# A change to a kernel

A Trainium2 kernel in raw Bass. Each change is traced through the code before it is run; then its result is given, and at the end why.

## The inputs

The reference program's inputs, by name, type and shape:

~~~text
x: float32 [6250, 256]
src: int32 [100000]
dst: int32 [100000]
L0_gnn_w0: float32 [256, 256]
L0_gnn_w1: float32 [256, 256]
L0_mix_Wq: float32 [256, 256]
L0_mix_Wkv: float32 [512, 256]
L0_mix_Wproj: float32 [256, 256]
L0_mix_bproj: float32 [256]
L0_ffn_W_gat: float32 [256, 16]
L0_ffn_att_src: float32 [4, 4]
L0_ffn_att_dst: float32 [4, 4]
L0_ffn_b_gat: float32 [16]
L0_ffn_ln_gamma: float32 [16]
L0_ffn_ln_beta: float32 [16]
L0_ffn_W1: float32 [4, 256, 512]
L0_ffn_b1: float32 [4, 512]
L0_ffn_W2: float32 [4, 512, 256]
L0_ffn_b2: float32 [4, 256]
L0_ffn_edge_index: int32 [2, 131072]
~~~

## The kernel

This version passes the check below. Parts that the changes do not touch are left out, as marked.

~~~python
from contextlib import ExitStack
import concourse.bass as bass
from concourse import mybir
F32, I32, I16, F16, BF16, U16 = (mybir.dt.float32, mybir.dt.int32, mybir.dt.int16, mybir.dt.float16,
                                 mybir.dt.bfloat16, mybir.dt.uint16)
DVE, PE = mybir.EngineType.DVE, mybir.EngineType.PE
ALU, ACT, AX = mybir.AluOpType, mybir.ActivationFunctionType, mybir.AxisListType
P = 128
BANK = 512
N, D = 6250, 256
NB = -(-N // P)
TAIL = N - (NB - 1) * P
NPAD = NB * P
C = D // P
HEAD = 32
EPS = 1e-5
NE, F = 4, 512
FC = F // P
GH, GC = 4, 4
HW = GH * GC
ROW = HW + GH
G = 16
# ... lines 23 to 28 stand in the diff
        self.E = edges
        self.turns = turns
        self.per_turn = 2 * -(-edges // (2 * P * turns))
        self.T = self.per_turn * turns
        most = (edges + NB * (P - 1)) // P
        self.NT = -(-most // G) * G
        self.chunks = [(a, min(BANK, self.NT - a)) for a in range(0, self.NT, BANK)]
        self.full = edges // self.T
        self.rest = edges - self.full * self.T
# ... lines 38 to 43 stand in the diff
        self.tensor, self.words, self.at = tensor, words, 0
    def take(self, n, dtype=F32):
        words = n if dtype in (F32, I32) else -(-n // 2)
        a = self.at
        self.at += words
        assert self.at <= self.words, (self.at, self.words)
        ap = self.tensor[:, a:a + words]
        return ap if dtype is F32 else ap.bitcast(dtype)[:, 0:n]
class Steps:
    def __init__(self, eng, sem):
        self.eng, self.sem, self.base, self.k, self.turn = eng, sem, 0, 0, None
    def value(self):
        return self.base + self.k if self.turn is None else self.turn + (self.base + self.k)
    def did(self, ins):
        ins.then_inc(self.sem, 1)
        self.k += 1
    def settle(self):
        self.eng.wait_ge(self.sem, self.value())
    def do(self, ins):
        self.did(ins)
        self.settle()
    def enter(self, i, per_turn):
        self.base, self.k, self.turn = self.base + self.k, 0, i * per_turn
    def leave(self, turns, per_turn):
        assert self.k == per_turn, (self.k, per_turn)
        self.base, self.k, self.turn = self.base + turns * per_turn, 0, None
def layer(nc, io):
    ctx = ExitStack()
    with ctx:
        sem_names = []
        def sem(name):
            sem_names.append(name)
            return ctx.enter_context(nc.semaphore(name))
        def sb(name, cols, dtype=F32, rows=P):
            return ctx.enter_context(nc.sbuf_tensor(name, [rows, cols], dtype))
        msg_d = nc.dram_tensor("messages", (NPAD, D), F32, kind="Internal").ap()
        q_d = nc.dram_tensor("q_t", (P, C * NPAD), F32, kind="Internal").ap()
        xt_d = nc.dram_tensor("x2n_t", (P, C * NPAD), F32, kind="Internal").ap()
        row_d = nc.dram_tensor("gat_rows", (NPAD, ROW), F32, kind="Internal").ap()
        q_dv = q_d.rearrange("p (c n) -> p c n", c=C)
        xt_dv = xt_d.rearrange("p (c n) -> p c n", c=C)
        x_sb = sb("x_sb", NB * D)
        sort_words = 3 * TM + TM // 2 + NTM + TM + (3 * (CONV.T + GAT.T)) // 2 + 2 * (CONV.T + GAT.T)
        arena_words = max(NB * D + sort_words, GAT.NT * ROW)
        arena_t = sb("arena", arena_words)
# ... lines 89 to 99 left out
        rows_all = arena_t[:, 0:GAT.NT * ROW]
        ffn = Carve(arena_t, arena_words)
        w1 = ffn.take(C * NE * F)
        w2 = ffn.take(NE * FC * D)
        xt3 = ffn.take(2 * C * P)
        hT = ffn.take(2 * F)
        outb = ffn.take(D)
        b2_row = ffn.take(NE * D)[0:1, :]
        idx = {CONV: sb("conv_idx", CONV.NT + G, I32), GAT: sb("gat_idx", GAT.NT + G, I32)}
        dlo = {CONV: sb("conv_dlo", CONV.NT + G, F16), GAT: sb("gat_dlo", GAT.NT + G, F16)}
        conv_at = sb("conv_at", CONV.NT + 1, I16, 1)
# ... lines 111 to 117 stand in the diff
        iota_p = sb("iota_p", P, F16)
        iota_b = sb("iota_b", 64)
        zero16 = sb("zero16", P, F16)
        ident = sb("ident", P)
        ident_b = sb("ident_b", P, BF16)
        ident_big = sb("ident_big", P, BF16)
        ones = sb("ones", P)
        ones16 = sb("ones16", 1, F16)
        before = sb("before", P)
        headmask = sb("headmask", P)
        cnt, off, til, cumt, base, totf = (sb(n, NB) for n in ("cnt", "off", "til", "cumt", "base", "totf"))
# ... lines 129 to 134 left out
        shared_words = 6416
        shared_t = sb("shared", shared_words)
# ... lines 137 to 139 left out
        cpw = ph.take(C * D)
        bp_row = ph.take(D)[0:1, :]
        cv = Carve(shared_t, shared_words)
        cv.at = ph.at
        w_wk = ph.take(C * 512)
        w_kv = ph.take(C * 512)
        w_q = ph.take(C * D)
        w_p = ph.take(C * D)
        xnT, kexp, vv, qq, msgb = (ph.take(D) for _ in range(5))
        cbt = ph.take(C * P)
        rows = cv.take(G * D)
# ... lines 151 to 177 stand in the diff
        const_ready = sem("const_ready")
        edges_in = {CONV: sem("conv_edges_in"), GAT: sem("gat_edges_in")}
        pads_set = {CONV: sem("conv_pads_set"), GAT: sem("gat_pads_set")}
        x_in, w_in, wg_in, ffn_in, small_in = (sem(n) for n in ("x_in", "w_in", "wg_in", "ffn_in", "small_in"))
        x_pad = sem("x_pad")
        dve_step, act_step, marks = sem("dve_step"), sem("act_step"), sem("marks")
        sorts = {}
        for g, nm in ((CONV, "conv"), (GAT, "gat")):
            sorts[g] = {k: sem(f"{nm}_{k}") for k in
                        ("unpacked", "counted", "prefix", "based", "basecol", "compared", "blocks",
                         "block_known", "onehots", "puts", "placed", "sorted")}
        var_ready, std_ready = [sem("var1"), sem("var2")], [sem("std1"), sem("std2")]
        xn_ready, xt_psum, xt_ready = sem("xn_ready"), sem("xt_psum"), sem("xt_ready")
        kv_psum, w_psum, q_psum = sem("kv_psum"), sem("w_psum"), sem("q_psum")
        kexp_ready, v_ready, k_ready, qexp_ready, q_ready = (sem(n) for n in (
            "kexp_ready", "v_ready", "k_ready", "qexp_ready", "q_ready"))
        msg_ready, msg_stored, msg_free, q_stored, q_free = (sem(n) for n in (
            "msg_ready", "msg_stored", "msg_free", "q_stored", "q_free"))
        ctx_used, ctx_done = sem("ctx_used"), sem("ctx_done")
        ctx_masked, cp_psum, cp_ready = sem("ctx_masked"), sem("cp_psum"), sem("cp_ready")
        q_back, den_psum, qn_ready, at_psum, at_added = (sem(n) for n in (
            "q_back", "den_psum", "qn_ready", "at_psum", "at_added"))
        conv_staged = sem("conv_staged")
# ... lines 201 to 208 stand in the diff
            "gat_kept", "gat_noh", "max_psum", "max_taken"))
        dm_ready = sem("dm_ready")
        oh_ready, ohT_psum, ohT_ready, dm_psum, z_ready, ee_ready, m_ready, sum_done = (sem(n) for n in (
            "oh_ready", "ohT_psum", "ohT_ready", "dm_psum", "z_ready", "ee_ready", "m_ready", "sum_done"))
        self_e, gate_z, gate_e, gvar, gstd, gates_ready = (sem(n) for n in (
            "self_e", "gate_z", "gate_e", "gvar", "gstd", "gates_ready"))
        xt3_in = [sem("xt3_in0"), sem("xt3_in1")]
        hid_psum, hid_ready, y_psum, y_taken, out_free, out_stored = (sem(n) for n in (
            "hid_psum", "hid_ready", "y_psum", "y_taken", "out_free", "out_stored"))
        block = ctx.enter_context(nc.Block())
        def hold(eng, s, value):
            eng.wait_ge(s, value)
            eng.sem_inc(marks, 1)
        def columns(engine, row, at, n, most):
            return nc.values_load_multi_w_load_instructions(
                row[0:1, bass.ds(at, n)], engines=[engine], min_val=0, max_val=most,
                skip_runtime_bounds_check_because="they are columns of blocks, below the last block by construction")[1]
        dm_most = (NB - 1) * 2 * GH
        sum_most = (NB - 1) * ROW + BANK - PER_BANK * ROW
        @block.sync
        def _(sp):
            def load_edges(g):
                t, s = io["edges"][g]
                for dst, src in ((tg, t), (sr, s)):
                    sp.dma_start(dst[0:g.full, 0:g.T],
                                 src[0:g.full * g.T].rearrange("(p t) -> p t", t=g.T)).then_inc(edges_in[g], 16)
# ... lines 235 to 248 left out
            for dst, src in ((w_kv, "WkvT"), (w_q, "WqT"), (w_p, "WprojT")):
                sp.dma_start(dst.rearrange("p (c n) -> p c n", c=C), io[src].rearrange(chunked, p=P)).then_inc(w_in, 16)
            sp.dma_start(bp_row[:], io["bproj"].rearrange("(a n) -> a n", a=1)).then_inc(w_in, 16)
            sp.dma_start(b1_col[:], io["b1T"]).then_inc(small_in, 16)
            for k, name in enumerate(("att_src", "att_dst", "b_gat", "gamma", "beta")):
                src = io[name].rearrange("(a n) -> a n", a=1).broadcast_to((P, HW))
                sp.dma_start(smalls[:, k * HW:(k + 1) * HW], src).then_inc(small_in, 16)
            sp.wait_ge(pads_set[GAT], 2)
            load_edges(GAT)
            sp.sem_inc(msg_free, 1)
            sp.sem_inc(q_free, 1)
            with sp.Fori(0, NB) as t:
                hold(sp, msg_ready, t + 2)
                sp.dma_start(msg_d[bass.ds(t * P, P), :], msgb).then_inc(msg_stored, 16)
                hold(sp, q_ready, t + 2)
                sp.dma_start(q_dv[:, :, bass.ds(t * P, P)], qq.rearrange("p (c n) -> p c n", c=C)).then_inc(q_stored, 16)
                hold(sp, msg_stored, t * 16 + 16)
                sp.sem_inc(msg_free, 1)
                hold(sp, q_stored, t * 16 + 16)
                sp.sem_inc(q_free, 1)
            with sp.Fori(0, NB) as t:
                hold(sp, qn_ready, t + 1)
                sp.dma_start(qexp.rearrange("p (c n) -> p c n", c=C), q_dv[:, :, bass.ds(t * P, P)]).then_inc(q_back, 16)
# ... lines 272 to 286 stand in the diff
            x3 = xt3.rearrange("p (b c n) -> p b c n", b=2, c=C)
            sp.dma_start(x3[:, 0], xt_dv[:, :, 0:P]).then_inc(xt3_in[0], 16)
            sp.sem_inc(out_free, 1)
            with sp.Fori(0, NB // 2) as u:
                for k in range(2):
                    hold(sp, hid_psum, u * (2 * NE) + (k * NE + 1))
                    sp.dma_start(x3[:, 1 - k], xt_dv[:, :, bass.ds(u * (2 * P) + (k + 1) * P, P)]).then_inc(xt3_in[1 - k], 16)
                    hold(sp, y_taken, u * (2 * NE) + (k * NE + NE + 2))
                    sp.dma_start(io["out"][bass.ds(u * (2 * P) + k * P, P), :], outb).then_inc(out_stored, 16)
                    hold(sp, out_stored, u * 32 + (k + 1) * 16)
                    sp.sem_inc(out_free, 1)
            sp.wait_ge(y_taken, NB * NE + 2)
# ... lines 299 to 301 left out
        def _(pool):
# ... lines 303 to 320 left out
            gp.tensor_copy(ident_b[:], ident[:]).then_inc(const_ready, 1)
            gp.tensor_scalar(ident_big[:], ident[:], BIG, None, ALU.mult).then_inc(const_ready, 1)
# ... lines 323 to 326 left out
            for g in (CONV, GAT):
                gp.memset(idx[g][:], 0).then_inc(const_ready, 1)
                gp.memset(dlo[g][:], -1.0).then_inc(const_ready, 1)
# ... lines 330 to 346 left out
        def _(dve):
            V = nc.vector
            st = Steps(dve, dve_step)
# ... lines 350 to 416 left out
            def place_column(g, n, k):
# ... lines 418 to 420 left out
                V.tensor_scalar(slot1h[k % RING][:, 0:g.NT], iota_t[:, 0:g.NT], shi[g][:, col], None,
                                ALU.is_equal).then_inc(s["onehots"], 1)
                V.tensor_scalar(lo1h[k % RING][:], iota_p[:], slo[g][:, col], None, ALU.is_equal
                                ).then_inc(s["onehots"], 1)
            def take_sorted(g):
                s = sorts[g]
                dve.wait_ge(s["placed"], g.T + RING + 1)
# ... lines 428 to 435 left out
            def layernorm_stats(n):
# ... lines 437 to 450 left out
                V.tensor_tensor(var[:], st2[:], st1[:], ALU.add).then_inc(var_ready[n], 1)
                dve.wait_ge(std_ready[n], 1)
                do(V.reciprocal(rstd[:], st2[:]))
            def normalise(out, t):
                return V.tensor_scalar(out, nodes(x_sb, t), mean[:, bass.ds(t, 1)], rstd[:, bass.ds(t, 1)],
                                       ALU.subtract, ALU.mult)
# ... lines 457 to 469 left out
            normalise(xn, 0).then_inc(xn_ready, 1)
            def elu_parts(t, last=False):
                if not last:
                    dve.wait_ge(xt_psum, t + 1)
                    normalise(xn, t + 1).then_inc(xn_ready, 1)
# ... lines 475 to 481 left out
                V.scalar_tensor_tensor(kk, ps[:, 5, 0:D], 0.0, kexp, ALU.max, ALU.add).then_inc(k_ready, 1)
# ... lines 483 to 486 left out
                V.scalar_tensor_tensor(qq, ps[:, 7, 0:D], 0.0, qexp, ALU.max, ALU.add).then_inc(q_ready, 1)
# ... lines 488 to 502 left out
            dve.sem_inc(qn_ready, 1)
# ... lines 504 to 515 left out
            dve.sem_inc(conv_added, RING - 1)
            dve.sem_inc(at_added, 1)
            def conv_onehot(i, k):
                dve.wait_ge(conv_psum, i * G + (k + 1))
                V.tensor_scalar(oh1[k % RING], iota_p[:], dlo[CONV][:, bass.ds(i * G + k, 1)], None,
                                ALU.is_equal).then_inc(conv_oh, 1)
            def conv_add(i, k, at):
                dst = acc[:, bass.ds(at, D)]
                dve.wait_ge(conv_psum, i * G + (k + 1 + RING))
                dve.wait_ge(conv_added, i * G + (k + RING))
                V.tensor_tensor(dst, dst, ps[:, 4 + k % RING, 0:D], ALU.add).then_inc(conv_added, 1)
            def conv_turn(i, attention):
                ats = columns(DVE, conv_at, i * G, G, (NB - 1) * D)
                sorted_ = 0
                for k in range(G):
# ... lines 531 to 535 left out
                    if attention and k == 6:
# ... lines 537 to 540 left out
                        V.tensor_tensor(kk, qexp, xn, ALU.mult).then_inc(qn_ready, 1)
                    if attention and k == 14:
                        dve.wait_ge(at_psum, i + 1)
                        V.tensor_tensor(nodes(x_sb, i), nodes(x_sb, i), ps[:, 3, 0:D], ALU.add).then_inc(at_added, 1)
            conv_onehot(0, 0)
            conv_onehot(0, 1)
            with dve.Fori(0, NB) as i:
                st.enter(i, 2)
                conv_turn(i, True)
            st.leave(NB, 2)
            with dve.Fori(NB, GAT.turns) as i:
                conv_turn(i, False)
            last_at = columns(DVE, conv_at, CONV.NT, 1, (NB - 1) * D)
            conv_add(0, CONV.NT - 1, last_at[0])
            dve.wait_ge(conv_added, CONV.NT + RING)
            dve.wait_ge(at_added, NB + 1)
            V.scalar_tensor_tensor(x_sb[:], acc, 0.0, x_sb[:], ALU.max, ALU.add).then_inc(x2_ready, 1)
# ... lines 558 to 567 stand in the diff
                do(V.tensor_copy(hr[:, a:b, 0:HW], ps[:, q, 0:(b - a) * HW].rearrange("p (t r) -> p t r", r=HW)))
            dve.wait_ge(small_in, 16 * 6)
            tmp3 = ad_tmp.rearrange("p (t r) -> p t r", r=HW)
            tmp4 = ad_tmp.rearrange("p (t h c) -> p t h c", h=GH, c=GC)
            dm2 = dm.rearrange("p (t r) -> p t r", r=2 * GH)
            def param(k):
                return smalls[:, k * HW:(k + 1) * HW].rearrange("p (a r) -> p a r", a=1).broadcast_to((P, NB, HW))
            for k, dst in ((0, hr[:, :, HW:ROW]), (1, dm2[:, :, 0:GH])):
                do(V.tensor_tensor(tmp3, hr[:, :, 0:HW], param(k), ALU.mult))
# ... lines 577 to 600 stand in the diff
            do(V.tensor_tensor(t4, hr[:, :, HW:ROW], dm2[:, :, 0:GH], ALU.add))
# ... lines 602 to 634 stand in the diff
            do(V.tensor_tensor(tmp4, hr[:, :, 0:HW].rearrange("p t (h c) -> p t h c", h=GH), spread(es3), ALU.mult))
            for q, (a, b) in enumerate(((0, PER_BANK), (PER_BANK, NB))):
                sums = ps[:, q, 0:(b - a) * ROW].rearrange("p (t r) -> p t r", r=ROW)
                do(V.tensor_tensor(tmp3[:, a:b], tmp3[:, a:b], sums[:, :, 0:HW], ALU.add))
                do(V.tensor_tensor(den3[:, a:b], es3[:, a:b], sums[:, :, HW:ROW], ALU.add))
            do(V.tensor_scalar(den, den, 1e-16, None, ALU.add))
            do(V.reciprocal(den, den))
            do(V.tensor_tensor(tmp4, tmp4, spread(den3), ALU.mult))
            do(V.tensor_tensor(tmp3, tmp3, param(2), ALU.add))
            def per_node(ap):
                return ap.rearrange("p (t a) -> p t a", a=1).broadcast_to((P, NB, HW))
# ... lines 646 to 651 left out
            V.tensor_scalar(st2[:], st2[:], 1 / HW, EPS, ALU.mult, ALU.add).then_inc(gvar, 1)
# ... lines 653 to 677 left out
            dve.sem_inc(y_taken, 2)
            with dve.Fori(0, NB) as t:
                hold(dve, out_free, t + 1)
                for e in range(NE):
                    dve.wait_ge(y_psum, t * NE + (e + 3))
                    if e:
                        dve.wait_ge(y_taken, t * NE + (e + 2))
                    V.scalar_tensor_tensor(outb, ps[:, 6 + e % 2, 0:D], gate[:, bass.ds(t * NE + e, 1)],
                                           outb if e else nodes(x_sb, t), ALU.mult, ALU.add).then_inc(y_taken, 1)
        @block.scalar
        def _(act):
            A = nc.scalar.activation
            def std(n):
                act.wait_ge(var_ready[n], 1)
                A(st2[:], var[:], ACT.Sqrt).then_inc(std_ready[n], 1)
            std(0)
            def take_xt(at_least):
                act.wait_ge(xt_psum, at_least)
                A(xnT, ps[:, 3, 0:D], ACT.Copy).then_inc(xt_ready, 1)
            take_xt(1)
            def take_block(t, last=False):
                act.wait_ge(kv_psum, t + 1)
                act.wait_ge(ctx_used, t + 1)
                A(kexp, ps[:, 5, 0:D], ACT.Exp).then_inc(kexp_ready, 1)
                A(vv, ps[:, 5, D:2 * D], ACT.Copy).then_inc(v_ready, 1)
# ... lines 703 to 705 left out
                A(msgb, ps[:, 4, D:2 * D], ACT.Copy).then_inc(msg_ready, 1)
                act.wait_ge(q_psum, t + 1)
                A(qexp, ps[:, 7, 0:D], ACT.Exp).then_inc(qexp_ready, 1)
# ... lines 709 to 713 left out
            def scale_column(g, n, k):
# ... lines 715 to 718 left out
                A(put_lo[k % RING][:], lo1h[k % RING][:], ACT.Copy, scale=lo[g][:, col]).then_inc(s["puts"], 1)
# ... lines 720 to 723 left out
            act.wait_ge(q_stored, 16 * NB)
            act.wait_ge(sorts[CONV]["sorted"], 1)
            def stage(st_, g, h, at, staged):
                A(st_[:, h * HALF:(h + 1) * HALF], idx[g][:, bass.ds(at, HALF)], ACT.Copy).then_inc(staged, 1)
            for h in range(2):
                stage(st_conv, CONV, h, h * HALF, conv_staged)
            with act.Fori(0, GAT.turns) as i:
                for k in range(GAT.per_turn):
                    scale_column(GAT, i * GAT.per_turn, k)
                    for h in range(2):
                        if k == (h + 1) * GAT.per_turn // 2 - 1:
# ... lines 735 to 744 stand in the diff
            rg3 = rg.rearrange("p (j r) -> p j r", r=ROW)
            sb3 = sbf.rearrange("p (j h) -> p j h", h=GH)
            with act.Fori(0, GAT.NT // G) as i:
                for h in range(2):
                    for k in range(h * HALF, (h + 1) * HALF):
                        hold(act, gat_in[k], i * 16 + 16)
                    w = HALF * ROW
                    A(rows_all[:, bass.ds(i * (G * ROW) + h * w, w)], rg[:, h * w:(h + 1) * w], ACT.Copy)
                    act.wait_ge(max_psum, i * G + (h + 1) * HALF)
                    A(sb3[:, h * HALF:(h + 1) * HALF, :], rg3[:, h * HALF:(h + 1) * HALF, HW:ROW],
                      ACT.Copy).then_inc(gat_kept, 1)
# ... lines 756 to 766 stand in the diff
            A(eself, eself, ACT.Exp).then_inc(gate_e, 1)
            act.wait_ge(small_in, 16 * 6)
            with act.Fori(0, NB) as t:
                for e in range(NE):
                    act.wait_ge(hid_psum, t * NE + (e + 1))
                    act.wait_ge(y_psum, t * NE + (e + 1))
                    for c in range(FC):
                        ins = A(hT[:, (e % 2) * F + c * P:(e % 2) * F + (c + 1) * P],
                                ps[:, 4 + e % 2, c * P:(c + 1) * P], ACT.Gelu, bias=b1_col[:, e * FC + c:e * FC + c + 1])
                    ins.then_inc(hid_ready, 1)
# ... lines 777 to 785 stand in the diff
                    ins = M(out, left[c], right[c], start=(c == 0), stop=(c == C - 1))
                return ins
            def cut(ap, w):
                return [ap[:, c * w:(c + 1) * w] for c in range(C)]
            def sort_offsets(g):
                s = sorts[g]
                pe.wait_ge(s["counted"], 1)
                M(ps[:, 2, 0:NB], before[:], cnt[:], start=True, stop=True)
                M(ps[:, 2, 64:64 + NB], ones[:], cnt[:], start=True, stop=True).then_inc(s["prefix"], 1)
                pe.wait_ge(s["based"], 1)
                M(ps[0:NB, 2, 128:129], base[0:1, :], ones[0:1, 0:1], start=True, stop=True).then_inc(s["basecol"], 1)
                pe.wait_ge(s["compared"], 1)
                for q, (a, w) in enumerate(g.chunks):
                    ins = M(ps[0:1, 3 + q, 0:w], ones16[0:NB, 0:1], cmpb[0:NB, a:a + w], start=True, stop=True)
                ins.then_inc(s["blocks"], 1)
            def clear(bank, w):
                return M(ps[:, bank, 0:w], zero16[:], iota_t[:, 0:w], start=True, stop=False, skip_group_check=True)
            def sort_begin(g):
                pe.sem_inc(sorts[g]["placed"], RING)
                for q, (a, w) in enumerate(g.chunks):
                    clear(q, w)
            def place_column(g, n, k):
                s = sorts[g]
                pe.wait_ge(s["puts"], n + (k + 1))
                for put in (put_hi[k % RING], put_lo[k % RING]):
                    for q, (a, w) in enumerate(g.chunks):
                        ins = M(ps[:, q, 0:w], put[:], slot1h[k % RING][:, a:a + w], start=False, stop=False,
                                skip_group_check=True)
                ins.then_inc(s["placed"], 1)
            def sort_end(g):
                M(ps[:, 0, 0:1], zero16[:], iota_t[:, 0:1], start=False, stop=True,
                  skip_group_check=True).then_inc(sorts[g]["placed"], 1)
# ... lines 818 to 822 left out
            pe.sem_inc(ctx_used, 1)
            pe.wait_ge(xn_ready, 1)
            transposed(xn).then_inc(xt_psum, 1)
            def project(t, rows_, last=False):
                pe.wait_ge(xt_ready, t + 1)
                chunks(ps[:, 5, :], cut(xnT, P), cut(w_kv, 512)).then_inc(kv_psum, 1)
                pe.wait_ge(msg_ready, t + 1)
                chunks(ps[:, 4, :], cut(xnT, P), cut(w_wk, 512)).then_inc(w_psum, 1)
                pe.wait_ge(q_ready, t + 1)
                for o in range(C):
                    ins = chunks(ps[:, 7, o * P:(o + 1) * P],
                                 [w_q[:, c * D + o * P:c * D + (o + 1) * P] for c in range(C)], cut(xnT, P))
                ins.then_inc(q_psum, 1)
# ... lines 836 to 840 left out
                for c in range(C):
                    one = slice(c * P, (c + 1) * P)
                    M(ps[:, 6, c * P:(c + 1) * P], vv[0:rows_, one], kk[0:rows_, one], start=False, stop=last,
                      skip_group_check=True)
                    ins = M(ps[:, 6, 256 + c:257 + c], kk[0:rows_, one], ones[0:rows_, 0:1], start=False, stop=last,
                            skip_group_check=True)
                ins.then_inc(ctx_used, 1)
            pe.sem_inc(msg_ready, 1)
            pe.sem_inc(q_ready, 1)
# ... lines 850 to 853 left out
            pe.sem_inc(ctx_done, 1)
# ... lines 855 to 857 left out
            M(ps[:, 7, 0:D], cbt[:, P:2 * P], w_p[:, D:2 * D], start=True, stop=True).then_inc(cp_psum, 1)
# ... lines 859 to 866 left out
            M(ps[:, 4 + RING - 1, 0:D], zero16[:], iota_t[:, 0:D], start=True, stop=True).then_inc(conv_psum, 1)
            pe.wait_ge(conv_psum, 1)
            pe.sem_inc(conv_psum, RING - 1)
            def conv_turn(i, attention):
                sorted_ = 0
                for k in range(G):
# ... lines 873 to 877 left out
                    if attention and k == 1:
                        pe.wait_ge(q_back, i * 16 + 16)
                        pe.wait_ge(at_added, i + 1)
                        for c in range(C):
                            ins = M(ps[:, 3, c * P:(c + 1) * P], ks[:, c * P:(c + 1) * P],
                                    qexp[:, c * P:(c + 1) * P], start=True, stop=True)
                        ins.then_inc(den_psum, 1)
                    if attention and k == 9:
# ... lines 886 to 888 left out
                              stop=False)
                        M(ps[:, 3, 0:D], ones[0:1, :], bp_row[:], start=False, stop=True).then_inc(at_psum, 1)
                    while sorted_ < GAT.per_turn * (k + 1) // G:
                        place_column(GAT, i * GAT.per_turn, sorted_)
                        sorted_ += 1
            with pe.Fori(0, NB) as i:
                conv_turn(i, True)
            with pe.Fori(NB, GAT.turns) as i:
                conv_turn(i, False)
            sort_end(GAT)
# ... lines 899 to 911 stand in the diff
            pe.sem_inc(max_psum, G)
            four = ident_big[:].rearrange("p (a n) -> p a n", a=1).broadcast_to((P, GH, P))
            with pe.Fori(0, GAT.NT // G) as i:
                for k in range(G):
                    bank = 4 + k % 4
                    pe.wait_ge(gat_noh, i * G + (k + 1))
                    pe.wait_ge(max_taken, i * (2 * G) + (2 * k + 1))
                    if k % HALF == 0:
                        pe.wait_ge(gat_kept, i * 2 + (k // HALF + 1))
                    M(ps[:, bank, :].rearrange("p (h n) -> p h n", h=GH), nohb[k % 4], four, start=True, stop=False)
                    for h in range(GH):
                        s1 = sbf[:, k * GH + h:k * GH + h + 1].broadcast_to((P, P))
# ... lines 924 to 963 stand in the diff
            def hidden(e, par):
                for f in range(FC):
                    at = e * F + f * P
                    ins = chunks(ps[:, 4 + e % 2, f * P:(f + 1) * P],
                                 [w1[:, c * NE * F + at:c * NE * F + at + P] for c in range(C)],
                                 [x3[:, par, c, :] for c in range(C)])
                ins.then_inc(hid_psum, 1)
            def outputs(e, n):
                pe.wait_ge(hid_ready, n + 1)
                pe.wait_ge(y_taken, n + 1)
# ... lines 974 to 996 left out
def kernel(x, src, dst, L0_gnn_w0, L0_gnn_w1, L0_mix_Wq, L0_mix_Wkv, L0_mix_Wproj, L0_mix_bproj, L0_ffn_W_gat,
# ... lines 998 to 1016 left out
    for name, a in arrays.items():
        io[name] = nc.dram_tensor(f"in_{name}", a.shape, mybir.dt.from_np(a.dtype), kind="ExternalInput").ap()
    io["out"] = nc.dram_tensor("out", (N, D), F32, kind="ExternalOutput").ap()
# ... lines 1020 to 1023 left out
~~~

## The check

Each version is built for the chip and then run in the instruction-level simulator with its race detector on. The run must end, and the outputs must be finite and agree with the reference within bounds. A version can fail by a data race, a semaphore race, a deadlock, NaN or inf, wrong values, a read of memory that it has not written, or a refusal by the build. The simulator fills memory that was never written with NaN and refuses most reads of bytes that still belong to an earlier tile.

## Change 1, to the kernel above

~~~diff
--- before.py
+++ after.py
@@ -23,6 +23,7 @@
 BIG = 1e30
 HALF = 8
 RING = 4
+OH_RING = 6
 PER_BANK = 25
 class Graph:
     def __init__(self, edges, turns):
@@ -38,6 +39,8 @@
 CONSTS = 9 + 2 + P // HEAD + 4
 CONV = Graph(100000, NB)
 GAT = Graph(131072, CONV.NT // G)
+HALVES = GAT.NT // HALF
+PASS2_TURNS = (HALVES - 3 - 2) // OH_RING
 TM, NTM = max(CONV.T, GAT.T), max(CONV.NT, GAT.NT)
 class Carve:
     def __init__(self, tensor, words):
@@ -111,7 +114,10 @@
         dm_at = sb("dm_at", GAT.NT, I16, 1)
         sum_at = sb("sum_at", GAT.NT, I16, 1)
         iota_t = sb("iota_t", NTM, F16)
-        slot1h = [sb(f"slot1h{k}", NTM, F16) for k in range(RING)]
+        slot_words = RING * -(-NTM // 2)
+        slot_t = sb("slot1h", slot_words)
+        slots_ = Carve(slot_t, slot_words)
+        slot1h = [slots_.take(NTM, F16) for _ in range(RING)]
         lo1h = [sb(f"lo1h{k}", P, F16) for k in range(RING)]
         put_hi = [sb(f"put_hi{k}", P, F16) for k in range(RING)]
         put_lo = [sb(f"put_lo{k}", P, F16) for k in range(RING)]
@@ -151,27 +157,30 @@
         oh1 = [cv.take(P) for _ in range(RING)]
         st_conv = cv.take(G, I32)
         ga = Carve(shared_t, shared_words)
-        w_g = ga.take(C * HW)
-        xn2, xnT2 = ga.take(D), ga.take(D)
         hrow = ga.take(NB * ROW)
         ad_tmp = ga.take(NB * HW)
         dm = ga.take(NB * 2 * GH)
-        rg = ga.take(G * ROW)
         st_gat = ga.take(G, I32)
-        sbf = ga.take(G * GH, BF16)
-        nohb = [ga.take(P, BF16) for _ in range(4)]
-        mx = ga.take(4 * GH)
-        ga_one = Carve(arena_t, arena_words)
-        ga_one.at = GAT.NT * ROW
-        ohf = [ga_one.take(HALF * P) for _ in range(2)]
-        ohT = ga_one.take(HALF * P)
-        zz, ee = ga.take(HALF * GH), ga.take(HALF * GH)
-        msg = ga.take(HALF * ROW)
         den = ga.take(NB * GH)
         eself = ga.take(NB * GH)
+        gate = ga.take(NB * NE)
+        g2 = Carve(shared_t, shared_words)
+        g2.at = ga.at
+        w_g = ga.take(C * HW)
+        xn2, xnT2 = ([ga.take(D) for _ in range(2)] for _ in range(2))
+        rg = ga.take(G * ROW)
+        sbf = ga.take(G * GH, BF16)
+        nohb = [ga.take(P, BF16) for _ in range(RING)]
+        mx = ga.take(RING * GH)
+        zz, ee = ([g2.take(HALF * GH) for _ in range(2)] for _ in range(2))
+        msg = [g2.take(HALF * ROW) for _ in range(2)]
+        past = Carve(arena_t, arena_words)
+        past.at = GAT.NT * ROW
+        over_slots = Carve(slot_t, slot_words)
+        ohf = [past.take(HALF * P) for _ in range(3)] + [g2.take(HALF * P) for _ in range(OH_RING - 3)]
+        ohT = [over_slots.take(HALF * P) for _ in range(2)]
         b1_col = sb("b1_col", NE * FC)
         smalls = sb("smalls", 5 * HW)
-        gate = ga.take(NB * NE)
         ps = ctx.enter_context(nc.psum_tensor("ps", [P, 8, BANK], F32))
         def nodes(ap, t, w=D):
             return ap[:, bass.ds(t * w, w)]
@@ -201,8 +210,9 @@
         row_in = [sem(f"row_in{k}") for k in range(G)]
         conv_oh, conv_psum, conv_added = sem("conv_oh"), sem("conv_psum"), sem("conv_added")
         x2_ready = sem("x2_ready")
-        xn2_ready, xt2_psum, xt2_ready, xt2_stored, xt2_free, h_psum = (sem(n) for n in (
-            "xn2_ready", "xt2_psum", "xt2_ready", "xt2_stored", "xt2_free", "h_psum"))
+        xn2_ready, xt2_psum, xt2_ready, xt2_free, h_psum = (sem(n) for n in (
+            "xn2_ready", "xt2_psum", "xt2_ready", "xt2_free", "h_psum"))
+        xt2_stored = [sem("xt2_stored0"), sem("xt2_stored1")]
         hrow_ready, hrow_stored = sem("hrow_ready"), sem("hrow_stored")
         gat_staged, gat_in = sem("gat_staged"), [sem(f"gat_in{k}") for k in range(G)]
         gat_kept, gat_noh, max_psum, max_taken = (sem(n) for n in (
@@ -272,15 +282,22 @@
                 hold(sp, q_back, t * 16 + 16)
             sp.wait_ge(x2_ready, 1)
             sp.dma_start(w_g.rearrange("p (c n) -> p c n", c=C), io["W_gat"].rearrange(chunked, p=P)).then_inc(wg_in, 16)
-            sp.sem_inc(xt2_free, 1)
-            with sp.Fori(0, NB) as t:
+            sp.sem_inc(xt2_free, 2)
+            def store_xt2(t, k, u):
                 hold(sp, xt2_ready, t + 1)
-                sp.dma_start(xt_dv[:, :, bass.ds(t * P, P)], xnT2.rearrange("p (c n) -> p c n", c=C)).then_inc(xt2_stored, 16)
-                hold(sp, xt2_stored, t * 16 + 16)
-                sp.sem_inc(xt2_free, 1)
+                sp.dma_start(xt_dv[:, :, bass.ds(t * P, P)],
+                             xnT2[k].rearrange("p (c n) -> p c n", c=C)).then_inc(xt2_stored[k], 16)
+            with sp.Fori(0, NB // 2) as u:
+                for k in range(2):
+                    store_xt2(u * 2 + k, k, u)
+                for k in range(2):
+                    hold(sp, xt2_stored[k], u * 16 + 16)
+                    sp.sem_inc(xt2_free, 1)
+            store_xt2(NB - 1, 0, NB // 2)
+            sp.wait_ge(xt2_stored[0], 16 * (NB // 2 + 1))
             sp.wait_ge(hrow_ready, 1)
             sp.dma_start(row_d.rearrange("(t p) r -> p t r", p=P), hrow.rearrange("p (t r) -> p t r", r=ROW)).then_inc(hrow_stored, 16)
-            sp.wait_ge(m_ready, GAT.NT // HALF)
+            sp.wait_ge(m_ready, -(-ffn.at // (HALF * ROW)))
             sp.dma_start(w1.rearrange("p (c n) -> p c n", c=C), io["W1"].rearrange(chunked, p=P)).then_inc(ffn_in, 16)
             sp.dma_start(w2.rearrange("p (c n) -> p c n", c=NE * FC), io["W2"].rearrange(chunked, p=P)).then_inc(ffn_in, 16)
             sp.dma_start(b2_row[:], io["b2"].rearrange("e n -> (e n)").rearrange("(a n) -> a n", a=1)).then_inc(ffn_in, 16)
@@ -558,10 +575,14 @@
             take_sorted(GAT)
             dve.wait_ge(x2_ready, 1)
             layernorm_stats(1)
-            with dve.Fori(0, NB) as t:
+            def normalise_x2(t, k):
                 dve.wait_ge(xt2_psum, t + 1)
-                normalise(xn2, t).then_inc(xn2_ready, 1)
-            dve.wait_ge(h_psum, NB)
+                normalise(xn2[k], t).then_inc(xn2_ready, 1)
+            with dve.Fori(0, NB // 2) as u:
+                for k in range(2):
+                    normalise_x2(u * 2 + k, k)
+            normalise_x2(NB - 1, 0)
+            dve.wait_ge(h_psum, NB + 2)
             hr = hrow.rearrange("p (t r) -> p t r", r=ROW)
             split = BANK // HW
             for q, (a, b) in enumerate(((0, split), (split, NB))):
@@ -577,24 +598,24 @@
                 do(V.tensor_reduce(dst, tmp4, AX.X, ALU.add))
             V.tensor_copy(dm2[:, :, GH:], hr[:, :, HW:ROW]).then_inc(hrow_ready, 1)
             dve.wait_ge(hrow_ready, 1)
-            dve.sem_inc(max_taken, 8)
+            dve.sem_inc(max_taken, 2 * RING)
+            def not_target(at, k):
+                V.tensor_scalar(nohb[k % RING], iota_p[:], dlo[GAT][:, bass.ds(at, 1)], 1.0,
+                                ALU.is_equal, ALU.subtract).then_inc(gat_noh, 1)
+            for k in range(RING):
+                not_target(k, k)
             with dve.Fori(0, GAT.NT // G) as i:
                 ats = columns(DVE, dm_at, i * G, G, dm_most)
-                for k in range(G + 1):
-                    if k < G:
-                        dve.wait_ge(max_psum, i * G + (k + G - 3))
-                        V.tensor_scalar(nohb[k % 4], iota_p[:], dlo[GAT][:, bass.ds(i * G + k, 1)], 1.0,
-                                        ALU.is_equal, ALU.subtract).then_inc(gat_noh, 1)
-                    if k:
-                        j = k - 1
-                        m4 = mx[:, (j % 4) * GH:(j % 4 + 1) * GH]
-                        dst = dm[:, bass.ds(ats[j] + GH, GH)]
-                        dve.wait_ge(max_psum, i * G + (j + 1 + G))
-                        V.tensor_reduce(m4, ps[:, 4 + j % 4, :].rearrange("p (h e) -> p h e", h=GH), AX.X,
-                                        ALU.max).then_inc(max_taken, 1)
-                        dve.wait_ge(max_taken, i * (2 * G) + (2 * j + 9))
-                        V.tensor_tensor(dst, dst, m4, ALU.max).then_inc(max_taken, 1)
-            dve.wait_ge(max_taken, 2 * GAT.NT + 8)
+                for k in range(G):
+                    m4 = mx[:, (k % RING) * GH:(k % RING + 1) * GH]
+                    dst = dm[:, bass.ds(ats[k] + GH, GH)]
+                    dve.wait_ge(max_psum, i * G + (k + 1 + G))
+                    V.tensor_reduce(m4, ps[:, 4 + k % RING, :].rearrange("p (h e) -> p h e", h=GH), AX.X,
+                                    ALU.max).then_inc(max_taken, 1)
+                    not_target(i * G + (k + RING), k)
+                    dve.wait_ge(max_taken, i * (2 * G) + (2 * k + 1 + 2 * RING))
+                    V.tensor_tensor(dst, dst, m4, ALU.max).then_inc(max_taken, 1)
+            dve.wait_ge(max_taken, 2 * GAT.NT + 2 * RING)
             t4 = ad_tmp[:, 0:NB * GH].rearrange("p (t h) -> p t h", h=GH)
             do(V.tensor_tensor(t4, dm2[:, :, GH:], dm2[:, :, 0:GH], ALU.add))
             do(V.scalar_tensor_tensor(dm2[:, :, GH:], t4, 0.2, t4, ALU.mult, ALU.max))
@@ -602,33 +623,51 @@
             do(V.scalar_tensor_tensor(t4, t4, 0.2, t4, ALU.mult, ALU.max))
             V.tensor_tensor(t4, t4, dm2[:, :, GH:], ALU.subtract).then_inc(dm_ready, 1)
             dve.wait_ge(self_e, 1)
-            z3, e3 = (a.rearrange("p (j h) -> p j h", h=GH) for a in (zz, ee))
-            mg = msg.rearrange("p (j r) -> p j r", r=ROW)
-            mg4 = mg[:, :, 0:HW].rearrange("p j (h c) -> p j h c", h=GH)
-            dmp = ps[:, 6, 0:HALF * 2 * GH].rearrange("p (j r) -> p j r", r=2 * GH)
-            def onehots(par, first):
+            z3, e3 = ([a.rearrange("p (j h) -> p j h", h=GH) for a in b] for b in (zz, ee))
+            mg = [a.rearrange("p (j r) -> p j r", r=ROW) for a in msg]
+            dmp = [ps[:, 6 + k, 0:HALF * 2 * GH].rearrange("p (j r) -> p j r", r=2 * GH) for k in range(2)]
+            def onehots(b, at):
                 for k in range(HALF):
-                    V.tensor_scalar(ohf[par][:, k * P:(k + 1) * P], iota_p[:], dlo[GAT][:, bass.ds(first + k, 1)],
-                                    None, ALU.is_equal).then_inc(oh_ready, 1)
-            onehots(0, 0)
-            with dve.Fori(0, GAT.NT // G) as i:
-                st.enter(i, 6)
-                for b in range(2):
-                    dve.wait_ge(sum_done, i * 2 + (b + 1))
-                    onehots(1 - b, i * G + (b + 1) * HALF)
-                    row3 = rows_all[:, bass.ds(i * (G * ROW) + b * HALF * ROW, HALF * ROW)].rearrange(
-                        "p (j r) -> p j r", r=ROW)
-                    dve.wait_ge(dm_psum, i * 2 + (b + 1))
-                    do(V.tensor_tensor(z3, row3[:, :, HW:ROW], dmp[:, :, 0:GH], ALU.add))
-                    do(V.scalar_tensor_tensor(z3, z3, 0.2, z3, ALU.mult, ALU.max))
-                    V.tensor_tensor(z3, z3, dmp[:, :, GH:], ALU.subtract).then_inc(z_ready, 1)
-                    dve.wait_ge(ee_ready, i * 2 + (b + 1))
-                    do(V.tensor_copy(mg[:, :, HW:ROW], e3))
-                    V.tensor_tensor(mg4, row3[:, :, 0:HW].rearrange("p j (h c) -> p j h c", h=GH),
-                                    e3.rearrange("p j (h a) -> p j h a", a=1).broadcast_to((P, HALF, GH, GC)),
-                                    ALU.mult).then_inc(m_ready, 1)
-            st.leave(GAT.NT // G, 6)
-            dve.wait_ge(sum_done, GAT.NT // HALF + 1)
+                    ins = V.tensor_scalar(ohf[at % OH_RING][:, k * P:(k + 1) * P], iota_p[:],
+                                          dlo[GAT][:, bass.ds(b * HALF + k, 1)], None, ALU.is_equal)
+                ins.then_inc(oh_ready, 1)
+            def rows_of(b):
+                return rows_all[:, bass.ds(b * (HALF * ROW), HALF * ROW)].rearrange("p (j r) -> p j r", r=ROW)
+            def exponents(b, at):
+                z, d = z3[at % 2], dmp[at % 2]
+                dve.wait_ge(dm_psum, b + 1)
+                do(V.tensor_tensor(z, rows_of(b)[:, :, HW:ROW], d[:, :, 0:GH], ALU.add))
+                do(V.scalar_tensor_tensor(z, z, 0.2, z, ALU.mult, ALU.max))
+                V.tensor_tensor(z, z, d[:, :, GH:], ALU.subtract).then_inc(z_ready, 1)
+            def messages(b, at):
+                e, m = e3[at % 2], mg[at % 2]
+                dve.wait_ge(ee_ready, b + 1)
+                st.did(V.tensor_copy(m[:, :, HW:ROW], e))
+                V.tensor_tensor(m[:, :, 0:HW].rearrange("p j (h c) -> p j h c", h=GH),
+                                rows_of(b)[:, :, 0:HW].rearrange("p j (h c) -> p j h c", h=GH),
+                                e.rearrange("p j (h a) -> p j h a", a=1).broadcast_to((P, HALF, GH, GC)),
+                                ALU.mult).then_inc(m_ready, 1)
+            def pass2_step(b, at, first=False, last=False):
+                exponents(b, at)
+                dve.wait_ge(sum_done, b + 1)
+                if not first:
+                    messages(b - 1, at - 1)
+                if not last or at + 3 < HALVES:
+                    onehots(b + 3, at + 3)
+            for b in range(3):
+                onehots(b, b)
+            for b in range(2):
+                pass2_step(b, b, first=(b == 0))
+            with dve.Fori(0, PASS2_TURNS) as u:
+                st.enter(u, 3 * OH_RING)
+                for k in range(OH_RING):
+                    pass2_step(u * OH_RING + (k + 2), k + 2)
+            st.leave(PASS2_TURNS, 3 * OH_RING)
+            for b in range(2 + PASS2_TURNS * OH_RING, HALVES):
+                pass2_step(b, b, last=True)
+            dve.wait_ge(sum_done, HALVES + 1)
+            messages(HALVES - 1, HALVES - 1)
+            dve.wait_ge(sum_done, HALVES + 3)
             es3, den3 = (a.rearrange("p (t h) -> p t h", h=GH) for a in (eself, den))
             def spread(ap):
                 return ap.rearrange("p t (h a) -> p t h a", a=1).broadcast_to((P, NB, GH, GC))
@@ -735,10 +774,15 @@
                             hold(act, conv_psum, i * G + ((h + 1) * HALF + RING))
                             stage(st_conv, CONV, h, i * G + (G + h * HALF), conv_staged)
             std(1)
-            with act.Fori(0, NB) as t:
-                act.wait_ge(xt2_psum, t + 2)
+            def take_xt2(t, k):
+                act.wait_ge(xt2_psum, t + 3)
                 act.wait_ge(xt2_free, t + 1)
-                A(xnT2, ps[:, 3, 0:D], ACT.Copy).then_inc(xt2_ready, 1)
+                act.wait_ge(h_psum, t + 1)
+                A(xnT2[k], ps[:, 3 + k, 0:D], ACT.Copy).then_inc(xt2_ready, 1)
+            with act.Fori(0, NB // 2) as u:
+                for k in range(2):
+                    take_xt2(u * 2 + k, k)
+            take_xt2(NB - 1, 0)
             act.wait_ge(hrow_ready, 1)
             for h in range(2):
                 stage(st_gat, GAT, h, h * HALF, gat_staged)
@@ -756,11 +800,23 @@
                     stage(st_gat, GAT, h, i * G + (G + h * HALF), gat_staged)
             act.wait_ge(dm_ready, 1)
             A(eself, ad_tmp[:, 0:NB * GH], ACT.Exp).then_inc(self_e, 1)
-            with act.Fori(0, GAT.NT // HALF) as b:
+            def copy_turned(b, at):
                 act.wait_ge(ohT_psum, b + 1)
-                A(ohT.rearrange("p (b n) -> p b n", b=2), ps[:, 4:6, :], ACT.Copy).then_inc(ohT_ready, 1)
-                act.wait_ge(z_ready, b + 1)
-                A(ee, zz, ACT.Exp).then_inc(ee_ready, 1)
+                if at >= 2:
+                    act.wait_ge(dm_psum, b - 1)
+                A(ohT[at % 2].rearrange("p (b n) -> p b n", b=2), ps[:, 2 + at % 2 * 2:4 + at % 2 * 2, :], ACT.Copy
+                  ).then_inc(ohT_ready, 1)
+            def exps(b, at):
+                act.wait_ge(z_ready, b + 2)
+                A(ee[at % 2], zz[at % 2], ACT.Exp).then_inc(ee_ready, 1)
+            copy_turned(0, 0)
+            copy_turned(1, 1)
+            with act.Fori(0, HALVES // 2 - 1) as u:
+                for k in range(2):
+                    copy_turned(u * 2 + (k + 2), k + 2)
+                    exps(u * 2 + k, k)
+            for b in range(HALVES - 2, HALVES):
+                exps(b, b)
             act.wait_ge(gvar, 1)
             A(st1[:], st2[:], ACT.Sqrt).then_inc(gstd, 1)
             act.wait_ge(gate_z, 1)
@@ -777,9 +833,9 @@
         @block.tensor
         def _(pe):
             M = nc.tensor.matmul
-            def transposed(src):
+            def transposed(src, bank=3):
                 for c in range(C):
-                    ins = nc.tensor.transpose(ps[:, 3, c * P:(c + 1) * P], src[:, c * P:(c + 1) * P], ident[:])
+                    ins = nc.tensor.transpose(ps[:, bank, c * P:(c + 1) * P], src[:, c * P:(c + 1) * P], ident[:])
                 return ins
             def chunks(out, left, right):
                 for c in range(C):
@@ -899,13 +955,20 @@
             pe.wait_ge(sorts[GAT]["sorted"], 1)
             flat = ps[:, 0:2, :].rearrange("p b n -> p (b n)")
             pe.wait_ge(wg_in, 16)
-            pe.sem_inc(xt2_psum, 1)
-            with pe.Fori(0, NB) as t:
+            pe.sem_inc(xt2_psum, 2)
+            pe.sem_inc(h_psum, 2)
+            def transpose_xn2(t, k):
                 pe.wait_ge(xn2_ready, t + 1)
-                transposed(xn2).then_inc(xt2_psum, 1)
+                transposed(xn2[k], 3 + k).then_inc(xt2_psum, 1)
+            def node_rows(t, k):
                 pe.wait_ge(xt2_ready, t + 1)
-                out = flat[:, bass.ds(t * HW, HW)]
-                chunks(out, cut(xnT2, P), cut(w_g, HW)).then_inc(h_psum, 1)
+                chunks(flat[:, bass.ds(t * HW, HW)], cut(xnT2[k], P), cut(w_g, HW)).then_inc(h_psum, 1)
+            transpose_xn2(0, 0)
+            with pe.Fori(0, NB // 2) as u:
+                for k in range(2):
+                    transpose_xn2(u * 2 + (k + 1), 1 - k)
+                    node_rows(u * 2 + k, k)
+            node_rows(NB - 1, 0)
             pe.wait_ge(hrow_ready, 1)
             clear(0, BANK)
             clear(1, BANK)
@@ -924,40 +987,53 @@
                         ins = M(ps[:, bank, h * P:(h + 1) * P], s1, ident_b[:], start=False, stop=(h == GH - 1))
                     ins.then_inc(max_psum, 1)
             pe.wait_ge(self_e, 1)
-            pe.sem_inc(sum_done, 1)
-            def turn_onehots(b, par):
-                pe.wait_ge(oh_ready, b * HALF + HALF)
+            pe.sem_inc(sum_done, 3)
+            pe.sem_inc(z_ready, 1)
+            def turn_onehots(b, at):
+                pe.wait_ge(oh_ready, b + 1)
                 for k in range(HALF):
-                    ins = nc.tensor.transpose(ps[:, 4 + k // 4, (k % 4) * P:(k % 4 + 1) * P],
-                                              ohf[par][:, k * P:(k + 1) * P], ident[:])
+                    ins = nc.tensor.transpose(ps[:, 2 + at % 2 * 2 + k // 4, (k % 4) * P:(k % 4 + 1) * P],
+                                              ohf[at % OH_RING][:, k * P:(k + 1) * P], ident[:])
                 ins.then_inc(ohT_psum, 1)
-            def fetch_targets(b):
+            def fetch_targets(b, at):
                 ats = columns(PE, dm_at, b * HALF, HALF, dm_most)
+                pe.wait_ge(z_ready, b)
                 pe.wait_ge(ohT_ready, b + 1)
                 for k in range(HALF):
-                    ins = M(ps[:, 6, k * 2 * GH:(k + 1) * 2 * GH], ohT[:, k * P:(k + 1) * P],
+                    ins = M(ps[:, 6 + at % 2, k * 2 * GH:(k + 1) * 2 * GH], ohT[at % 2][:, k * P:(k + 1) * P],
                             dm[:, bass.ds(ats[k], 2 * GH)], start=True, stop=True)
                 ins.then_inc(dm_psum, 1)
-            def sum_messages(b, par):
+            def sum_messages(b, at):
                 ats = columns(PE, sum_at, b * HALF, HALF, sum_most)
                 pe.wait_ge(m_ready, b + 1)
                 for k in range(HALF):
-                    ins = M(flat[:, bass.ds(ats[k], ROW)], ohf[par][:, k * P:(k + 1) * P],
-                            msg[:, k * ROW:(k + 1) * ROW], start=False, stop=False, skip_group_check=True)
+                    ins = M(flat[:, bass.ds(ats[k], ROW)], ohf[at % OH_RING][:, k * P:(k + 1) * P],
+                            msg[at % 2][:, k * ROW:(k + 1) * ROW], start=False, stop=False, skip_group_check=True)
                 ins.then_inc(sum_done, 1)
-            halves = GAT.NT // HALF
+            def pass2_step(b, at, first=False, last=False):
+                if not first:
+                    sum_messages(b - 2, at - 2)
+                if not last or at + 2 < HALVES:
+                    turn_onehots(b + 2, at + 2)
+                if not last or at + 1 < HALVES:
+                    fetch_targets(b + 1, at + 1)
             turn_onehots(0, 0)
-            fetch_targets(0)
-            with pe.Fori(0, halves // 2 - 1) as u:
-                for k in range(2):
-                    b = u * 2 + (k + 1)
-                    turn_onehots(b, (k + 1) % 2)
-                    sum_messages(u * 2 + k, k)
-                    fetch_targets(b)
-            turn_onehots(halves - 1, 1)
-            sum_messages(halves - 2, 0)
-            fetch_targets(halves - 1)
-            sum_messages(halves - 1, 1)
+            turn_onehots(1, 1)
+            ats0 = columns(PE, dm_at, 0, HALF, dm_most)
+            pe.wait_ge(ohT_ready, 1)
+            for k in range(HALF):
+                ins = M(ps[:, 6, k * 2 * GH:(k + 1) * 2 * GH], ohT[0][:, k * P:(k + 1) * P],
+                        dm[:, bass.ds(ats0[k], 2 * GH)], start=True, stop=True)
+            ins.then_inc(dm_psum, 1)
+            for b in range(2):
+                pass2_step(b, b, first=True)
+            with pe.Fori(0, PASS2_TURNS) as u:
+                for k in range(OH_RING):
+                    pass2_step(u * OH_RING + (k + 2), k + 2)
+            for b in range(2 + PASS2_TURNS * OH_RING, HALVES):
+                pass2_step(b, b, last=True)
+            for b in range(HALVES - 2, HALVES):
+                sum_messages(b, b)
             pe.wait_ge(ffn_in, 48)
             pe.sem_inc(y_psum, 2)
             x3 = xt3.rearrange("p (b c n) -> p b c n", b=2, c=C)
~~~

### Trace

1. Hunks in order.
- Constants: `OH_RING`, `HALVES`, `PASS2_TURNS`.
- `slot1h` becomes four carves of one tensor.
- The shared carve is reordered, with `g2` overlaying its end. `xn2`, `xnT2`, `zz`, `ee`, `msg` and `ohT` become pairs, and `ohf` becomes a ring of six.
- `xt2_stored` is split in two. SP stores in pairs, and its FFN load waits for a smaller `m_ready`.
- DVE: paired normalise, `not_target` issued four blocks ahead, pass 2 as a software pipeline.
- ACT: `take_xt2`, `copy_turned`, `exps`.
- PE: transposes in banks 3 and 4, then pass 2 with banks 2 to 5 for turned one-hots, 6 and 7 for targets, 0 and 1 for sums.

2. Sizes. CONV: 106223//128 = 829, so NT = 832. GAT turns = 52, and 137295//128 = 1072, so NT = 1072. HALVES = 134 and PASS2_TURNS = 129//6 = 21. The loop covers b = 2..127 and the tail 128..133. In the loop `at = k + 2` and b = 6u+k+2, so at and b agree modulo 6 and modulo 2.

3. Space. Each slot takes 536 words, so `slot_t` has 2144 and two `ohT` need 2048. `ga` up to `gate`: 980+784+392+16+196*3 = 2760. Then w_g 32, xn2 512, xnT2 512, rg 320, sbf 32, nohb 256, mx 16 reach 4440. `g2` from 2760: zz and ee 128, msg 320, giving 3208, and three ohf reach 6280, below 6416. Arena: T is 784 and 1040, sort_words = 12136, total 24680. `past` ends at 21440+3072 = 24512. All carves fit.

4. Do overlays meet live data? `g2` covers w_g, xn2, xnT2, rg, sbf, nohb and mx. Its first write follows DVE's `wait_ge(self_e, 1)`. That wait comes after `max_taken` reached its end, so PE has finished with sbf and nohb, and after ACT's last read of rg, since the `eself` activation sits later on ACT's in-order queue. The last xnT2 stores are awaited by SP before it issues the `hrow` store that feeds the gathers. The Pool lines that gather into `rg` are left out, so whether they run past turn 66 is not visible. `ohT` lies over slot1h, whose last readers precede `sorted`. `hrow`, `dm`, `den`, `eself` and `gate` lie below 2760 and stay untouched.

5. x2 phase. `xt2_psum` starts at 2. DVE t=0 and 1 pass, and t=2 needs 3, transpose 0, which frees xn2[0]. ACT waits `t + 3`, its own transpose. Can `xnT2[k]` be overwritten early? At t=2 ACT needs `h_psum` 3 = 2+1, so node_rows(0) is done, and `xt2_free` 3, so store 0 has landed.
PE order is transpose 0, 1, rows 0, transpose 2, rows 1. Transpose 2 into bank 3 follows rows(0)'s wait for `xt2_ready` 1, so ACT has left that bank. Transpose 3 has the same cover. The last trip u=23 transposes 47 and 48, then `node_rows(48, 0)`. DVE waits 49+2 = 51, all rows.

6. Store side. Each parity has one DMA in flight on its own semaphore, as the Trainium skill's DMA page asks. u=0 waits 16 on each, and the final wait is 16*25 = 400: 24 stores plus one. Could SP and ACT lock? SP frees after issuing stores 2u and 2u+1. ACT's t=1 needs only 2 of the initial `xt2_free`, so SP gets both.

7. Max pass. `not_target(0..3)` fills four buffers, then at k DVE waits `max_psum` i*16+k+17, matmul k, before rewriting nohb[k%4] for k+4. PE's `gat_noh` k+1 is its own block. The reduce of k gives 8+2k+1, and the tensor_tensor waits exactly `2 * k + 1 + 2 * RING`, covering both its mx and the previous dm write. The last extra dlo columns are 1072..1075 of 1088, set by the Pool memset. No gap here.

8. Pass 2 startup. PE adds 3 to `sum_done` and 1 to `z_ready`, turns 0 and 1, and fetches 0 into bank 6. Step 0: turn(2) needs `oh_ready` 3, in DVE's prologue, and reuses banks 2-3 after `ohT_ready` 1. fetch(1) needs `z_ready` 1 and `ohT_ready` 2. Step 1: turn(3) needs onehots(3), issued in DVE step 0, and fetch(2) needs `z_ready` 2, exponents(0), just what frees bank 6.
Is `z_ready` ambiguous with two incrementers? DVE can add only after `dm_psum`, which PE produces after its own increment, and ACT's wait b+2 needs every contribution.

9. A middle step, b=10.
- PE sum(8) waits `m_ready` 9. messages(8) sits in DVE step 9, which waits `dm_psum` 10 (fetch(9), PE step 8), `sum_done` 10 (seven sums) and `ee_ready` 9.
- exps(8) follows copy_turned(10): `ohT_psum` 11 from PE step 8, `dm_psum` 9 from step 7.
- PE turn(12) needs onehots(12), DVE step 9. fetch(11) needs `z_ready` 11 (exponents(9)) and `ohT_ready` 12, copy 11, whose inputs exist.
Every dependence points backwards, so no cycle.

10. Buffer reuse at b=10. DVE waits `sum_done` 11 = 3+8, sums 0..7. It then writes msg[9%2], last read by sum(7), and ohf[13%6=1], last used by half 7. zz[0] is written after messages(8) waited `ee_ready` 9, so exps(8) has read it. ee[0] is written by exps(10) after exponents(10), which DVE runs after messages(8). ohT[0] is rewritten by copy 10 after `dm_psum` 9, fetch(8). Concurrent engines stay on different banks: 2-3 against 4-5, 6 against 7.

11. Dropped per-instruction signals. Onehots increments once on the eighth instruction, and messages signals `m_ready` on the multiply while the copy only does `st.did`. Does PE see the copy? The Trainium skill calls the VectorE queue strict FIFO, and the copy precedes the signalled multiply. The copy and the multiply write disjoint columns and both read `e`, so no read-after-write lies between them. The Trainium skill's warning about same-engine reads concerns a consumer on DVE itself. The exponents chain keeps its `do` settles. Counts per step are 2+1, times 6 = 18, equal to `3 * OH_RING` in enter and leave.

12. Ends. DVE onehots stop at b=130 (133). PE turns stop at b=131 (133), fetches at 132 (133), and sums 132 and 133 follow. ACT's 66 turns copy up to 133 and exponentiate up to 131, then 132 and 133. DVE waits 135 = 132 sums before messages(133) rewrites msg[1], last read by sum(131), then 137 = all 134.

13. Early FFN load. `ffn.at` = 4096+4096+512+1024+256+1024 = 11008, and the wait is 69 halves. Messages 0..68 have finished with columns below 11040, and their exponents came earlier. Later reads start at 11040, above every weight.

14. PE's loop body now loads 96 columns into registers, 16 per step, each used at once. Whether the builder reuses them is not shown. Expressions such as `b - 2` stay non-negative.

15. Weighing. No fault was found in counts, banks, overlays or tails. The riskiest access is `ohf[3..5]` over xn2, xnT2 and rg, closed by `dve.wait_ge(self_e, 1)`. Remaining doubt lies in register pressure and the unseen Pool lines. The forecast is that the version should pass.

Verdict before the run: it passes the check (chance of passing: 83 in 100).

### Result

The version passed the check.

## Why change 1 passed

A near version failed with a data race:

~~~text
RaceCondition: Single-core race (core 0)
WRITE(shared) without proper synchronization with prior op READ(shared) which is PE instruction #19912, but this WRITE is only synchronized with PE instructions through #19911.
Prior Instruction I-7605 :  PE Matmult out=[dt.float32@ps_set:R[PE_tmp_7603][[4096, 128], [1, 20]]] in=[dt.float32@shared_set+3048:[[6416, 128], [1, 20]], dt.float32@shared_set+5256:[[6416, 128], [1, 128]]] start_tensor_calc=False stop_tensor_calc=False tile_size=(128, 128) tile_position=(0, 0) 
[cut]
~~~

From that version to this one:

~~~diff
--- before.py
+++ after.py
@@ -666,4 +666,5 @@
             for b in range(2 + PASS2_TURNS * OH_RING, HALVES):
                 pass2_step(b, b, last=True)
+            dve.wait_ge(sum_done, HALVES + 1)
             messages(HALVES - 1, HALVES - 1)
             dve.wait_ge(sum_done, HALVES + 3)
~~~

Pass 2 keeps two `msg` buffers, and the place most easily broken is the drained end. `messages(HALVES - 1, HALVES - 1)`, half 133, rewrites msg[1], last read by `sum_messages` of half 131.

The last `pass2_step`, b = 133, waits `sum_done` 134. PE starts that semaphore at 3, so 134 means sums 0 to 130 are done. That is enough for its own `messages(132)` into msg[0], but not for msg[1]. The added `dve.wait_ge(sum_done, HALVES + 1)` waits 135, sums 0 to 131.

The near version lacks only that line. Its message names a PE matmul reading shared+3048 and shared+5256. By the carves, msg[1] starts at 2760 + 64 + 64 + 160 = 3048, and ohf[5] at 3208 + 2048 = 5256. Half 131 uses exactly these (131 % 6 = 5, odd), so the read is the first matmul of its sum. The writer is not printed; likely it is the `V.tensor_copy` or multiply of `messages(133)`.

"Only through #19911" fits too: `exponents(133)` waits `dm_psum` 134, the end of `fetch_targets` for 133, which PE issues just before sum 131. The waits on `ee_ready` prove nothing about that sum.

The rule, from the message and code: a write over a PE operand needs a wait implying that PE read has finished.

The trace in hindsight. Step 12 decided it: "DVE waits 135 = 132 sums before messages(133) rewrites msg[1], last read by sum(131)" closes exactly the race that the near run shows. Step 10 closes the same buffer in mid-loop, with `sum_done` 11 meaning sums 0 to 7. Step 15 ranked another overlay as riskiest, but its line `dve.wait_ge(self_e, 1)` does stand ahead of those writes.

Step 4 left the Pool gathers into `rg` open because those lines are left out; the checker reported no conflict there. Step 14 left register reuse open; the build accepted the kernel. Chip behaviour was not run.

To carry over. When a loop becomes a software pipeline over paired buffers, recheck the drain step by step: a final stage called outside the step function loses that function's reuse wait, so count which reader the last wait before it really covers.
